# A change to a kernel

A Trainium2 kernel in raw Bass. Each change is traced through the code before it is run; then its result is given, and at the end why.

## The inputs

From the reference program:

~~~python
kernel_name = 'mk_decoder_preln_d2_seqx_r4_b05f59'
~~~

The reference program's inputs, by name, type and shape:

~~~text
x: float32 [8, 256, 512]
ctx_2048: float32 [8, 256, 512]
L0_attn_W_qkv: float32 [512, 1536]
L0_attn_W_o: float32 [512, 512]
L0_xattn_time_decay: float32 [512]
L0_xattn_time_first: float32 [512]
L0_ffn_weight: float32 [512, 512]
L1_attn_qkv_w: float32 [1536, 512]
L1_attn_proj_w: float32 [512, 512]
L1_attn_proj_b: float32 [512]
L1_xattn_wq: float32 [512, 512]
L1_xattn_bq: float32 [512]
L1_xattn_wkv: float32 [1024, 512]
L1_xattn_bkv: float32 [1024]
L1_xattn_wp: float32 [512, 512]
L1_xattn_bp: float32 [512]
L1_ffn_gate_w: float32 [512, 8]
L1_ffn_w0: float32 [8, 512, 1024]
L1_ffn_w1: float32 [8, 512, 1024]
L1_ffn_wo: float32 [8, 1024, 512]
L1_ffn_decoder_segment_ids: int32 [4, 512]
L1_ffn_decoder_positions: int32 [4, 512]
~~~

## The kernel

This version passes the check below. Parts that the changes do not touch are left out, as marked.

~~~python
from contextlib import ExitStack
import concourse.bass as bass
from concourse import mybir
import numpy as np
F32 = mybir.dt.float32
F32R = mybir.dt.float32r
BF16 = mybir.dt.bfloat16
I32 = mybir.dt.int32
U32 = mybir.dt.uint32
ALU = mybir.AluOpType
ACT = mybir.ActivationFunctionType
AX = mybir.AxisListType
P = 128
NB, T, D = 8, 256, 512
TT = T // P
NT = NB * TT
KT_D = D // P
# ... lines 18 to 23 left out
SLOT_TILES = NT * 2 + NE - 1
# ... lines 25 to 64 left out
class Chain:
    def __init__(self, eng, sem):
        self.eng, self.sem, self.n = eng, sem, 0
    def fresh(self):
        self.eng.sem_clear(self.sem)
        self.n = 0
# ... lines 71 to 74 left out
class Attention:
    T_LAG, V_LAG = 2, 3
    def __init__(self, name, sem, items, banded=False, causal=False):
# ... lines 78 to 82 left out
        for i in range(self.units):
            before, between, after = items.get(i, ((), (), ()))
# ... lines 85 to 88 left out
        self.place, self.lead, self.ahead = {}, [], [0, 0, 0]
# ... lines 90 to 100 left out
        self.free = [sem(f"{name}_work{k}_free") for k in range(3)]
# ... lines 102 to 106 left out
        self.probs_ready = sem(f"{name}_probs_ready")
        self.pv_done = sem(f"{name}_pv_done")
        self.on_ready = sem(f"{name}_on_ready")
        self.x_done = sem(f"{name}_x_done")
        if banded:
            self.edge_ready = sem(f"{name}_edge_ready")
            self.keys_ready = sem(f"{name}_keys_ready")
            self.biased = sem(f"{name}_biased")
# ... lines 115 to 119 left out
    def keys(self, t):
        if self.banded:
            return (0 if t == 0 else P - WIN), NK1
        return 0, (P * (t + 1) if self.causal else T)
# ... lines 124 to 127 left out
    def use(self, b, kind, index):
        off, bank, pos, ahead = self.place[(kind, index)]
        if isinstance(b, int) and b - off < 0:
            return ahead
        return (b - off) * self.per[bank] + self.ahead[bank] + pos
    def by_scalar(self, kind, index):
        if kind == "k":
            return not self.banded
        return kind in ("T0", "turn", "wx") or (kind == "x" and (index == 0 or self.causal))
    def bank(self, kind, index):
        return self.place[(kind, index)][1]
    def run(self, eng, order, work, pass_on, mine=lambda kind, index: True, head=None):
        for kind, index, _, _ in self.lead:
            if mine(kind, index):
                work(kind, index, 0)
        def batch(b):
            if head is not None:
                head(b)
            for i, step in enumerate(self.plan):
                if isinstance(b, int) and not any(0 <= b + op[2] < NB for s in self.plan[i:] for op in s):
                    return
                for kind, index, off, bank in order(b, i, step):
                    d = b + off
                    if not isinstance(b, int) or 0 <= d < NB:
                        work(kind, index, d)
                    elif bank is not None:
                        pass_on(kind, index, bank, self.use(d, kind, index))
        for b in range(self.reach):
            batch(b)
        with eng.Fori(self.reach, NB - 1) as b:
            batch(b)
# ... lines 159 to 166 stand in the diff
        self.stats_ready = sem("cross_stats_ready")
        self.rstd_ready = sem("cross_rstd_ready")
        self.xn_ready = sem("cross_xn_ready")
        self.scores_full = sem("cross_scores_full")
        self.scores_done = sem("cross_scores_done")
        self.turned_full = sem("cross_turned_full")
        self.probs_ready = sem("cross_probs_ready")
        self.pv_full = sem("cross_pv_full")
        self.pv_done = sem("cross_pv_done")
        self.on_ready = sem("cross_on_ready")
        self.x_done = sem("cross_x_done")
        self.biased = sem("cross_biased")
        self.q_scaled = sem("cross_q_scaled")
        self.q_high = sem("cross_q_high")
        self.q_low = sem("cross_q_low")
        self.k_high = sem("cross_k_high")
        self.k_low = sem("cross_k_low")
        self.top_high = sem("cross_top_high")
        self.top_low = sem("cross_top_low")
        self.top_rows = sem("cross_top_rows")
        self.ones_ready = sem("cross_ones_ready")
# ... lines 188 to 216 stand in the diff
        body(b, b + 1)
    body(NB - 1, None)
def over_steps(eng, step):
    pairs = (NB - 3) // 2
    with_number = lambda s: step(s, s % 2, s < NB, s + 1 < NB, 1 <= s <= NB, s >= 2)
# ... lines 222 to 224 left out
        for par in range(2):
            step(m * 2 + par, par, True, True, True, True)
    for s in range(2 * pairs + 2, NB + 2):
        with_number(s)
def decoder(nc, x_in, ctx_t, w_qkv0, w_o0, decay, first, w_ffn, w_qkv1, w_p1, b_p1, w_q, b_q, w_kv,
# ... lines 230 to 232 left out
    with ExitStack() as ctx:
# ... lines 234 to 241 left out
        X = sb("X", [P, NT, D])
        W_at = nc.sbuf_base
        W = sb("W", [P, 24576])
# ... lines 245 to 275 left out
        NEG_EXP, FIRST, BQ, BK, SWQ = 0, 4, 8, 12, 16
# ... lines 277 to 279 left out
        QT = area(scr, 2048, KT_D, T)
        V = area(scr, 5120, TT, D)
        KT = area(scr, 6144, 2, T)
# ... lines 283 to 294 left out
        QST = [parts_of(f"query_rows_{k}", W_at, 8192 + 4096 * k, NH0, T) for k in range(2)]
        KST = [parts_of(f"key_rows_{k}", scr_at, 4096 * k, NH0, T) for k in range(2)]
        cV = [[area(W, 16384 + 528 * (2 * k + n), NH0, DH0 + 1) for n in range(TT)] for k in range(2)]
        cV[1][1] = area(scr, 14080, NH0, DH0 + 1)
        QF = area(W, 17968, T)
# ... lines 300 to 306 left out
        QH, QL, KHi, KLo = (parts_of(n, scr_at, 12032 + 512 * k, 2, T)
# ... lines 308 to 365 left out
        def ln_stats(dve, ch, st, b):
            for t in range(TT):
                last = dve.bn_stats(stats[:, t, :], X[:, bass.ds(TT * b + t, 1), :].rearrange("p a d -> p (a d)"))
            ch.done(last)
            for t in range(TT):
                last = dve.bn_aggr(mv[:, t, :], stats[:, t, :])
            ch.done(last)
            ch.done(dve.tensor_scalar(veps, mv[:, :, 1], LN_EPS, None, ALU.add))
            dve.tensor_scalar(rstd.bitcast(I32), veps.bitcast(I32), -0.5, 1597463007.0, ALU.mult,
                              ALU.add).then_inc(st.stats_ready, 1)
        def ln_newton(pool, ch, st, b):
            pool.wait_ge(st.stats_ready, b + 1)
            for n in range(3):
                ch.done(pool.tensor_tensor(newton, rstd, rstd, ALU.mult))
                ch.done(pool.tensor_tensor(newton, newton, veps, ALU.mult))
                ch.done(pool.tensor_scalar(newton, newton, -0.5, 1.5, ALU.mult, ALU.add))
                last = pool.tensor_tensor(rstd, rstd, newton, ALU.mult)
                if n < 2:
                    ch.done(last)
            last.then_inc(st.rstd_ready, 1)
        def ln_apply(dve, st, b, t, xn=xn):
# ... lines 387 to 410 left out
        def dve_wkv(dve, ch, kind, n, b):
# ... lines 412 to 420 left out
            elif kind == "exponents":
                c = n
                if c == 0:
                    for t in range(TT):
                        bank = causal.bank("wx", t)
                        dve.wait_ge(causal.free[bank], causal.use(b, "wx", t) + 1)
# ... lines 427 to 433 left out
            elif kind == "limits" and n == 0:
                dve.tensor_scalar(E1B, Fb, 0.0, None, ALU.min)
                ch.done(dve.tensor_scalar(E2B, Fb, 0.0, None, ALU.max))
                dve.sem_inc(wkv["exps_in"], 1)
# ... lines 438 to 464 left out
            elif kind == "y":
                ch.done(dve.tensor_tensor(Vc, NUM, DEN, ALU.mult))
                dve.sem_inc(wkv["y_ready"], 1)
        def pool_wkv_values(pool, ch, b):
# ... lines 469 to 471 left out
            pool.sem_inc(wkv["ev_ready"], 1)
# ... lines 473 to 501 left out
        def pe_attention(pe, st, w_in, w_out):
            KH = KH0 if st.causal else KH1
            def copied(b, items, fill=None):
# ... lines 505 to 507 left out
                for bank in range(3):
                    mine = [(order, count) for k, order, count in counts if k == bank]
                    if mine:
                        count = max(mine, key=lambda x: x[0])[1]
                        if not (isinstance(count, int) and count == 0):
                            pe.wait_ge(st.free[bank], count)
            def turn_probs(b, u, k):
# ... lines 515 to 520 left out
                pe.wait_ge(st.probs_ready, b * st.units + (u + 1))
# ... lines 522 to 526 left out
            def scores(b, u):
                t, w, j, h0 = st.unit(u)
                k0, nk = st.keys(t)
                if t == 0 and h0 == 0:
                    copied(b, [("q", j)] if st.banded else [("q", j), ("k", j)])
                    if st.banded:
                        pe.wait_ge(st.keys_ready, b * KT_D + (j + 1))
                queries = QT[:, j, t * P:(t + 1) * P]
                if st.causal and t == 0:
                    last = pe.matmul(ps[:, 2 * (u % 2), :], queries, KH[:, j, 0:4, 0:P], start=True, stop=True)
                else:
                    for a in range(2):
                        h = h0 + 2 * a
                        keys = KH[:, j, h:h + 2, k0:k0 + nk]
                        o = ps[:, 2 * (u % 2) + a, 0:2 * nk]
                        last = pe.matmul(o, queries, keys, start=True, stop=not st.banded)
                        if st.banded:
                            last = pe.matmul(o, ident_b, outside[:, t, :, :].rearrange("p h k -> p (h k)"),
                                             start=False, stop=True)
                last.then_inc(st.scores_ready, 1)
            def values(b, u):
                t, w, j, h0 = st.unit(u)
                needed = [(f"T{k}", u) for k in range(len(st.blocks(t)))]
                if w == 0:
                    pe.wait_ge(st.on_ready, b * TT + (t + 1))
# ... lines 552 to 568 left out
            def turn(o, src):
                return pe_turn(pe, o, src, ident)
            def work(kind, n, b):
# ... lines 572 to 602 left out
                elif kind == "turn":
                    pe.wait_ge(st.on_ready, b * TT + (n + 2))
# ... lines 605 to 610 left out
            def pass_on(kind, n, bank, use):
                if use > 0:
                    pe.wait_ge(st.free[bank], use)
                pe.sem_inc(st.full[bank], 1)
            st.run(pe, lambda b, i, step: step, work, pass_on)
        def consumer(eng, st):
            def full(kind, n, b):
                eng.wait_ge(st.full[st.bank(kind, n)], st.use(b, kind, n) + 1)
                return ps[:, WORK + st.bank(kind, n), :]
            def pass_on(kind, n, bank, use):
                eng.wait_ge(st.full[bank], use + 1)
                eng.sem_inc(st.free[bank], 1)
            return full, pass_on
        def by_head(act, o, j):
            for r in range(4):
                g = slice(32 * r, 32 * r + 32)
                last = act.copy(KH0[g, j, r, :], o[g, 0:T])
            return last
        def act_attention(act, ch, st):
            KH = KH0 if st.causal else KH1
            full, pass_on = consumer(act, st)
            def exponentials(b, u):
# ... lines 633 to 639 left out
                last.then_inc(st.probs_ready, 1)
            def work(kind, n, b):
# ... lines 642 to 657 left out
                last.then_inc(st.free[st.bank(kind, n)], 1)
            def order(b, i, step):
                at = [op[0] for op in step].index("V")
                s = [op for op in step if op[0] == "S"]
                mine = [[op for op in part if st.by_scalar(*op[0:2])] for part in (step[:at], step[at:])]
# ... lines 663 to 666 left out
        def dve_attention(dve, ch, st):
            full, pass_on = consumer(dve, st)
            dve.sem_inc(st.on_ready, 1)
# ... lines 670 to 672 left out
            def maxima(b, u):
# ... lines 674 to 687 left out
                dve.tensor_reduce(negmax[:, u % 2, :], sp, AX.X, ALU.max, negate=True).then_inc(st.negmax_ready, 1)
            def normalise_out(b, t):
# ... lines 690 to 695 left out
                last.then_inc(st.on_ready, 1)
            def residual(b, t, o):
                xt = X[:, bass.ds(b * TT + t, 1), :].rearrange("p a d -> p (a d)")
                if not st.causal:
                    dve.wait_ge(st.biased, b * TT + (t + 1))
                ch.done(dve.tensor_tensor(xt, xt, o, ALU.add))
                dve.sem_inc(st.free[st.bank("proj", t)], 1)
                dve.sem_inc(st.x_done, 1)
            def work(kind, n, b):
# ... lines 705 to 720 left out
                scale = float(st.dh) ** -0.5
                if kind == "proj":
                    return residual(b, n, o)
                if kind == "wy":
                    xt = X[:, bass.ds(b * TT + n, 1), :].rearrange("p a d -> p (a d)")
                    ch.done(dve.tensor_tensor(xt, xt, o, ALU.add))
                    dve.sem_inc(st.free[st.bank(kind, n)], 1)
                    dve.sem_inc(wkv["x_done"], 1)
# ... lines 729 to 747 left out
                last.then_inc(st.free[st.bank(kind, n)], 1)
            PREP_AT = {(0, 5): [0], (0, 6): [1], (0, 7): [2], (1, 1): [3], (1, 2): [4], (1, 3): [5]}
            def order(b, i, step):
                mine = [op for op in step if op[0] == "S" or (op[0] == "V" and (op[1] + 1) % st.per_tile == 0)
                        or (op[3] is not None and not st.by_scalar(*op[0:2]))]
                mine = [("V", op[1] // st.per_tile, op[2], None) if op[0] == "V" else op for op in mine]
# ... lines 754 to 768 left out
                after = [op for op in mine if op in step[v + 1:]]
# ... lines 770 to 778 left out
        def pool_attention(pool, ch, st, bias_row=None):
            def add_bias(b):
                for t in range(TT):
                    pool.wait_ge(st.xn_ready, TT * b + t + 1)
                    xt = X[:, bass.ds(TT * b + t, 1), :].rearrange("p a d -> p (a d)")
                    pool.tensor_tensor(xt, xt, rowb[:, bias_row, :], ALU.add).then_inc(st.biased, 1)
            def causal_batch(b):
                ch.fresh()
                has = lambda d: not isinstance(d, int) or 0 <= d < NB
# ... lines 788 to 805 left out
            def keys_by_head(b, j, half):
                if half == 0:
                    pool.wait_ge(st.free[st.bank("k", j)], st.use(b, "k", j) + 1)
                for h in (4 * half, 4 * half + 2):
                    keys = KT[:, j % 2:j % 2 + 1, :].to_broadcast([P, 2, T])
# ... lines 811 to 817 left out
            def batch(b, nxt):
                ch.fresh()
                for u in range(st.units):
# ... lines 821 to 824 left out
                    if st.banded:
                        _, c, n = st.blocks(st.unit(u)[0])[1]
                        pool.wait_ge(st.probs_ready, b * st.units + (u + 1))
# ... lines 828 to 855 left out
        def fp8_round(dve, ch, src, tmp):
# ... lines 857 to 859 left out
            return dve.tensor_tensor(src, src, tmp, ALU.subtract)
        def through_fp8(dve, ch, src, tmp, top, inverse, n):
            ch.done(fp8_steps(dve, ch, src, top, inverse))
            ch.done(dve.tensor_tensor(src, src, over_block(inverse, n), ALU.mult))
            ch.done(fp8_round(dve, ch, src, tmp))
            return dve.tensor_tensor(src, src, over_block(top, n), ALU.mult)
        def pe_cross(pe):
            st = cross
            taken = lambda i, kind, n: pe.wait_ge(st.free[st.bank(kind, n)], st.use(i, kind, n) + 1)
            def fill(i, kind, n):
                use = st.use(i, kind, n)
                if not (isinstance(use, int) and use == 0):
                    pe.wait_ge(st.free[st.bank(kind, n)], use)
# ... lines 873 to 875 left out
            def scores(i, par, u):
                t, j = divmod(u, KT_D)
                if t == 0:
                    pe.wait_ge(st.rows[j], i * 96 + 96)
                if u >= 2:
                    pe.wait_ge(st.scores_done, i * 8 + (u - 1))
                elif not (isinstance(i, int) and i == 0):
                    pe.wait_ge(st.probs_ready, i * 8 + (u - 1))
                for h in range(4):
                    last = pe.matmul(ps[:, 2 * (u % 2) + h // 2, (h % 2) * T:(h % 2 + 1) * T],
                                     QST[par][0:ROWS, 4 * j + h, t * P:(t + 1) * P], KST[par][0:ROWS, 4 * j + h, :],
                                     start=True, stop=True)
# ... lines 888 to 897 stand in the diff
                for h in range(4):
                    c = (4 * (j % 2) + h) * (DH0 + 1)
                    for k in range(TT):
                        last = pe.matmul(ps[:, 6 + j // 2, c:c + DH0 + 1], cPT[:, k, 4 * j + h, t * P:(t + 1) * P],
                                         cV[par][k][:, 4 * j + h, :], start=(k == 0), stop=(k == TT - 1))
                if j % 2 == 1:
                    last.then_inc(st.pv_full, 1)
            def turned_scores(i, par, n):
                j, k = divmod(n, TT)
                if n == 0:
                    pe.wait_ge(st.top_rows, i * 32 + 32)
                if n >= 2:
                    pe.wait_ge(st.probs_ready, i * 8 + (n - 1))
                for h in range(4):
                    last = pe.matmul(ps[:, 2 * (n % 2) + h // 2, (h % 2) * T:(h % 2 + 1) * T],
                                     KST[par][0:ROWS + 2, 4 * j + h, k * P:(k + 1) * P], QST[par][0:ROWS + 2, 4 * j + h, :],
                                     start=True, stop=True)
                last.then_inc(st.turned_full, 1)
            def top(i):
                pe.wait_ge(st.scores_done, i * 8 + 8)
                o = fill(i, "top", 0)
                for t in range(TT):
# ... lines 920 to 926 stand in the diff
                taken(i, "turn", t)
                o = fill(i, "proj", t)
                done(i, "proj", t, pe_project(pe, o, lambda k: OTb[:, k, :], lambda k: WpI[:, k, :]))
# ... lines 930 to 934 left out
            def scale(i):
                o = fill(i, "scale", 0)
                for t in range(TT):
                    last = pe.matmul(o[:, t * P:(t + 1) * P], step_rows[:, t, :], ident, start=True, stop=True)
                done(i, "scale", 0, last)
            def queries(i, j):
                if j == 0:
                    taken(i, "x", 0)
                    taken(i, "x", 1)
                o = fill(i, "q", j)
                done(i, "q", j, pe_project(pe, o[:, 0:T], lambda k: WqI[:, k, j * P:(j + 1) * P], lambda k: xqT[:, k, :]))
            def keys(i, j):
                if j == 0:
                    pe.wait_ge(ctx_loaded, i * 16 + 32)
                    if isinstance(i, int) and i == -1:
                        pe.wait_ge(st.weights_ready, 1)
                o = fill(i, "k", j)
                done(i, "k", j, pe_project(pe, o[:, 0:T], lambda k: Wkv[:, k, j * P:(j + 1) * P], lambda k: CT[:, k, :]))
            def context_values(i, n):
# ... lines 954 to 995 stand in the diff
            return w.rearrange("p (j d h) -> p j h d", j=KT_D, h=4)
        def act_cross(act, ch):
            st = cross
            def full(i, kind, n):
                act.wait_ge(st.full[st.bank(kind, n)], st.use(i, kind, n) + 1)
                return ps[:, WORK + st.bank(kind, n), :]
            def taken(kind, n, last):
                last.then_inc(st.free[st.bank(kind, n)], 1)
            def blocks(o):
                return o.bitcast(BF16)[:, 0:D].rearrange("p (k n) -> p k n", k=KT_D)
            def rows_out(i, j):
                if j >= 2:
                    act.wait_ge(st.rows[j - 2], i * 96 + 192)
                elif not (isinstance(i, int) and i == -1):
                    act.wait_ge(st.rows[j + 2], i * 96 + 96)
            def key_high(i, j):
                o = full(i, "k", j)
                rows_out(i, j)
                act.activation(KHi[:, j % 2, :], o[:, 0:T], ACT.Identity, bias=col[:, BK + j:BK + j + 1]
                               ).then_inc(st.k_high, 1)
            def query_high(i, j):
                act.wait_ge(st.q_scaled, i * 4 + (j + 5))
                if not (isinstance(i, int) and i == -1 and j == 0):
                    act.wait_ge(st.q_low, i * 4 + (j + 4))
                rows_out(i, j)
                bias, scale = col[:, BQ + j:BQ + j + 1], float(DH0) ** -0.5
                act.activation(QF, QF1[j % 2], ACT.Identity, bias=bias, scale=scale)
                act.activation(QH[:, j % 2, :], QF1[j % 2], ACT.Identity, bias=bias, scale=scale).then_inc(st.q_high, 1)
            def probs(i, n):
                j, k = divmod(n, TT)
                act.wait_ge(st.turned_full, i * 8 + (n + 1))
                act.activation(cPT[:, k, 4 * j:4 * j + 4, :], ps[:, 2 * (n % 2):2 * (n % 2) + 2, :].rearrange("p a (h q) -> p (a h) q", h=2),
                               ACT.Exp).then_inc(st.probs_ready, 1)
# ... lines 1029 to 1060 stand in the diff
                last = act.copy(by_channel(Wkv[:, k, 0:D]), raw[:, k, :].rearrange("p (j h d) -> p j h d", j=KT_D, h=4))
            last.then_inc(st.weights_ready, 1)
            st.over(act, step)
        def dve_cross(dve, ch):
            st = cross
            def full(i, kind, n):
                dve.wait_ge(st.full[st.bank(kind, n)], st.use(i, kind, n) + 1)
                return ps[:, WORK + st.bank(kind, n), :]
            def taken(kind, n, last):
                last.then_inc(st.free[st.bank(kind, n)], 1)
            def maxima(i, u):
                t, j = divmod(u, KT_D)
                dve.wait_ge(st.scores_full, i * 8 + (u + 1))
                dve.tensor_reduce(negtop[:, t, 4 * j:4 * j + 4],
                                  ps[:, 2 * (u % 2):2 * (u % 2) + 2, :].rearrange("p a (h k) -> p a h k", h=2),
                                  AX.X, ALU.max, negate=True).then_inc(st.scores_done, 1)
            def normalise(i, t, half):
                dve.wait_ge(st.pv_full, i * 4 - 3 + (2 * t + half))
                o = ps[:, 6 + half, 0:8 * (DH0 + 1)].rearrange("p (h d) -> p h d", h=8)
                ch.done(dve.reciprocal(crinv, o[:, :, DH0]))
                ch.done(dve.tensor_tensor(cOn[:, half * D // 2:(half + 1) * D // 2].rearrange("p (h d) -> p h d", h=8), o[:, :, 0:DH0],
                                          crinv.rearrange("p (h o) -> p h o", o=1).to_broadcast([P, 8, DH0]), ALU.mult))
                dve.sem_inc(st.pv_done, 1)
            def quantise_out(i, t):
                row = cOn.rearrange("p (o d) -> p o d", o=1)
                int8_steps(dve, ch, row, step_o[:, t:t + 1], step_s)
                in_int8(dve, ch, row, OQ.rearrange("p (o d) -> p o d", o=1), step_s, 1).then_inc(st.on_ready, 1)
            def quantise_x(b):
# ... lines 1089 to 1091 left out
                int8_steps(dve, ch, cxn, step_x, step_r)
                ch.done(in_int8(dve, ch, cxn, XQ, step_r, TT))
                for t in range(TT):
                    last = dve.tensor_scalar(step_rows[:, t, :], ones, step_x[:, t:t + 1], None, ALU.mult)
# ... lines 1096 to 1103 stand in the diff
                ch.done(dve.tensor_tensor(xt, xt, cOs, ALU.add))
                dve.sem_inc(st.x_done, 1)
            def top_low(i):
                o = ps[0:NH0, WORK + st.bank("top", 0), 0:T]
                dve.wait_ge(st.top_high, i + 1)
                ch.done(dve.tensor_tensor(TOPL[0:NH0, :], o, TOPH[0:NH0, :].bitcast(F32), ALU.subtract))
                dve.sem_inc(st.free[st.bank("top", 0)], 1)
                dve.sem_inc(st.top_low, 1)
# ... lines 1112 to 1123 stand in the diff
                dve.wait_ge(st.k_high, i * 4 + (j + 5))
                ch.done(dve.scalar_tensor_tensor(out=KLo[:, j % 2, :], in0=o, scalar=col[:, BK + j:BK + j + 1],
                                                 in1=KHi[:, j % 2, :].bitcast(F32), op0=ALU.add, op1=ALU.subtract))
                dve.sem_inc(st.free[st.bank("k", j)], 1)
                dve.sem_inc(st.k_low, 1)
            def context_values(i, par, n):
                o = full(i, "v", n)
# ... lines 1131 to 1163 stand in the diff
            ln_stats(dve, ch, st, 0)
            quantise_x(0)
            st.over(dve, step)
            ch.fresh()
        def pool_cross(pool, ch):
            st = cross
# ... lines 1170 to 1186 stand in the diff
                    last = pool.memset(cV[k][n][:, :, DH0:DH0 + 1], 1.0)
            ch.done(last)
            for k in range(2):
                ch.done(pool.memset(KST[k][ROWS:ROWS + 2, :, :].bitcast(F32), 1.0))
            pool.sem_inc(st.ones_ready, 1)
            ch.fresh()
            ln_newton(pool, ch, st, 0)
            st.over(pool, step)
        def sp_cross(sp):
            st = cross
            def by_head(tile, k):
                return tile[:, k, :].bitcast(F32)
# ... lines 1199 to 1223 stand in the diff
            for h in range(4):
                for dst, src in ((BQ, b_q), (BK, b_k), (SWQ, step_w[:, 0, 0, :])):
                    sp.dma_start(col[h:P:4, dst:dst + 4], src[DH0 * h:DH0 * (h + 1), :]).then_inc(st.columns, 16)
            st.over(sp, step)
# ... lines 1228 to 1247 left out
        def dve_prep_int8(dve, ch, w, part):
# ... lines 1249 to 1256 left out
            else:
                ch.done(dve.tensor_scalar(raw, raw, -127.0, ROUND, ALU.max, ALU.add))
                dve.tensor_scalar(out, raw, ROUND, None, ALU.subtract).then_inc(prep_ready[w + 1], 1)
# ... lines 1260 to 1308 left out
        def dve_linear(dve, ch):
            def step(s, par, own, following, before, behind):
                x = lin_x[par]
                blocks = x.rearrange("p a (b c) -> p (a b) c", c=P)
                top, inverse = lin_steps[par]
                ch.fresh()
                if own:
# ... lines 1316 to 1320 left out
                    fp8_steps(dve, ch, blocks, top, inverse).then_inc(lin["steps_ready"], 1)
                if following:
                    ln_stats(dve, ch, lin_norm, s + 1)
                if behind:
                    for t in range(TT):
                        dve.wait_ge(lin["out_ready"], TT * (s - 2) + t + 1)
                        xt = X[:, bass.ds(TT * (s - 2) + t, 1), :].rearrange("p a d -> p (a d)")
                        dve.tensor_tensor(xt, xt, ps[:, t, :], ALU.add).then_inc(lin["x_done"], 1)
# ... lines 1329 to 1343 left out
        def act_linear(act):
            def step(s, par, own, following, before, behind):
                x = lin_x[par]
                top, inverse = lin_steps[par]
# ... lines 1348 to 1369 left out
        def pe_linear(pe):
            def turn(b, par, t):
# ... lines 1372 to 1431 left out
        def dve_route(dve, ch):
# ... lines 1433 to 1460 left out
            dve.wait_ge(r["logits_ready"], NB)
# ... lines 1462 to 1467 left out
            dve.tensor_tensor(gate_tmp[:, 0, :], best[:, :, 1], best[:, :, 0], ALU.subtract).then_inc(r["gate_in"], 1)
# ... lines 1469 to 1584 left out
        UPS, DOWNS, RING = 2 * KT_D, KT_M // 2, 6
        CHUNKS = UPS + DOWNS
# ... lines 1587 to 1622 left out
        def chunks(i, known):
            out = []
            for c in range(CHUNKS):
# ... lines 1626 to 1631 left out
                before = (i - 1) * CHUNKS + (UPS + c - c0)
# ... lines 1633 to 1641 left out
        def pe_experts(pe):
# ... lines 1643 to 1661 left out
            def step(i, par, known):
                for c, slot, before in chunks(i, known):
# ... lines 1664 to 1673 left out
                    pe.wait_ge(ex["chunk_low"], before + 1)
# ... lines 1675 to 1689 left out
            pe.sem_inc(ex["chunk_used"], RING)
            turn_rows(0, 0)
            over_tiles(pe, step)
        def act_experts(act):
            def high(out, o):
                return act.copy(out, o)
            def load_rows(i, par):
                act.dma_start(XS[:, par, :], rows_dram[bass.ds(i * P, P), :]).then_inc(rows_in[par], 16)
# ... lines 1698 to 1709 left out
            def store_y(i):
                act.wait_ge(ex["y_ready"], i + 2)
                act.dma_start(y_dram[bass.ds(i * P, P), :], YS).then_inc(y_out, 16)
# ... lines 1713 to 1715 left out
            def step(i, par, known):
                first, last = known and i == 0, known and i == SLOT_TILES
# ... lines 1718 to 1721 left out
                for c, slot, before in chunks(i, known):
# ... lines 1723 to 1725 left out
                    act.wait_ge(ex["chunk_used"], before + 1)
# ... lines 1727 to 1746 left out
        def dve_experts(dve):
            def rows_low(i):
                dve.wait_ge(ex["xt_high"], i + 1)
                dve.tensor_tensor(XST[:, 1, :, :], ps[:, XBANK, :].rearrange("p (k n) -> p k n", k=KT_D),
                                  XST[:, 0, :, :].bitcast(F32), ALU.subtract).then_inc(ex["xt_low"], 1)
# ... lines 1752 to 1756 left out
            def hidden_low(i):
                dve.wait_ge(ex["ht_high"], i + 1)
                dve.tensor_tensor(HT[:, 1, :, :], ps[:, HBANK:HBANK + 2, :].rearrange("p a (k n) -> p (a k) n", n=P),
                                  HT[:, 0, :, :].bitcast(F32), ALU.subtract).then_inc(ex["ht_low"], 1)
            def step(i, par, known):
                first, last = known and i == 0, known and i == SLOT_TILES
                off = weights_at(dve, i, known)
                for c, slot, before in chunks(i, known):
                    dve.wait_ge(ex["chunk_high"], before + 1)
                    dve.tensor_tensor(ring[slot][:, 1, :], chunk_of_weights(off[c >= UPS], c),
                                      ring[slot][:, 0, :].bitcast(F32), ALU.subtract).then_inc(ex["chunk_low"], 1)
# ... lines 1768 to 1793 left out
        def dve_combine(dve, ch):
# ... lines 1795 to 1801 left out
            for n in range(NT):
                if n % 4 == 0:
                    dve.wait_ge(gathered_high[n // 4], 64)
                dve.scalar_tensor_tensor(out=X[:, n, :], in0=HIGH_Y[:, n, :], scalar=pair_gates[:, 1, n:n + 1],
                                         in1=X[:, n, :], op0=ALU.mult, op1=ALU.add).then_inc(combined, 1)
# ... lines 1807 to 1972 left out
~~~

## The check

Each version is built for the chip and then run in the instruction-level simulator with its race detector on. The run must end, and the outputs must be finite and agree with the reference within bounds. A version can fail by a data race, a semaphore race, a deadlock, NaN or inf, wrong values, a read of memory that it has not written, or a refusal by the build. The simulator fills memory that was never written with NaN and refuses most reads of bytes that still belong to an earlier tile.

## Change 1, to the kernel above

~~~diff
--- before.py
+++ after.py
@@ -159,8 +159,8 @@
         for b in range(NB - 1, NB + self.reach):
             batch(b)
 class Cross:
-    A = (("turn", 0), ("x", 0), ("scale", 0), ("q", 0), ("q", 1), ("q", 2), ("q", 3), ("turn", 1), ("v", 0))
-    B = (("proj", 0), ("x", 1), ("top", 0), ("k", 0), ("k", 1), ("k", 2), ("k", 3), ("proj", 1), ("v", 1))
+    A = (("x", 0), ("scale", 0), ("turn", 1), ("proj", 1), ("k", 1), ("k", 2), ("turn", 0), ("k", 3), ("proj", 0))
+    B = (("x", 1), ("q", 0), ("k", 0), ("q", 1), ("q", 2), ("top", 0), ("q", 3), ("v", 0), ("v", 1))
     def __init__(self, sem):
         self.full = [sem(f"cross_work{k}_full") for k in range(2)]
         self.free = [sem(f"cross_work{k}_free") for k in range(2)]
@@ -188,29 +188,28 @@
         self.columns = sem("cross_columns")
         self.weights_ready = sem("cross_weights_ready")
         self.rows = [sem(f"cross_rows_{j}") for j in range(KT_D)]
-    def has(self, i, kind):
+    def has(self, i, kind, n=0):
         if not isinstance(i, int):
             return True
-        if kind in ("turn", "proj"):
-            return 1 <= i <= NB
-        if kind in ("top", "S", "ST"):
-            return 0 <= i < NB
-        return -1 <= i <= NB - 2
+        first, last = {("turn", 0): (1, NB), ("proj", 0): (1, NB), ("turn", 1): (2, NB + 1), ("proj", 1): (2, NB + 1),
+                       ("values", 0): (1, NB), ("top", 0): (0, NB - 1), ("probs", 0): (0, NB - 1),
+                       ("probs", 1): (1, NB)}.get((kind, n), (-1, NB - 2))
+        return first <= i <= last
     def bank(self, kind, n):
         return 0 if (kind, n) in self.A else 1
     def use(self, i, kind, n):
         if not isinstance(i, int):
-            return i * 9 + (self.use(1, kind, n) - 9)
+            return i * 9 + (self.use(2, kind, n) - 18)
         mine = self.B if self.bank(kind, n) else self.A
-        before = sum(self.has(j, item[0]) for j in range(-1, i) for item in mine)
-        return before + sum(self.has(i, item[0]) for item in mine[:mine.index((kind, n))])
+        before = sum(self.has(j, *item) for j in range(-1, i) for item in mine)
+        return before + sum(self.has(i, *item) for item in mine[:mine.index((kind, n))])
     def over(self, eng, step):
         for i in (-1, 0, 1):
             step(i, i % 2)
         with eng.Fori(1, NB // 2 - 1) as m:
             for par in range(2):
                 step(m * 2 + par, par)
-        for i in (NB - 2, NB - 1, NB):
+        for i in range(NB - 2, NB + 2):
             step(i, i % 2)
 def over_batches(eng, body):
     with eng.Fori(0, NB - 1) as b:
@@ -888,10 +887,8 @@
                 last.then_inc(st.scores_full, 1)
             def values(i, par, u):
                 t, j = divmod(u, KT_D)
-                if u == 0:
-                    pe.wait_ge(st.probs_ready, i * 8)
-                    for n in range(TT):
-                        taken(i - 2, "v", n)
+                if t == 0:
+                    pe.wait_ge(st.probs_ready, i * 8 + (2 * j - 6))
                 first = isinstance(i, int) and i == 1
                 if u % 2 == 0 and not (first and t == 0):
                     pe.wait_ge(st.pv_done, i * 4 - 5 + u // 2)
@@ -920,7 +917,7 @@
                     last = pe.transpose(o[0:NH0, t * P:(t + 1) * P], negtop[:, t, :], ident)
                 done(i, "top", 0, last)
             def turn_out(i, t):
-                pe.wait_ge(st.on_ready, i * 2 + (t - 1))
+                pe.wait_ge(st.on_ready, i * 2 - (t + 1))
                 o = fill(i, "turn", t)
                 done(i, "turn", t, pe_turn(pe, o.bitcast(BF16), OQ, ident_b))
             def project_out(i, t):
@@ -954,42 +951,60 @@
                 o = fill(i, "v", n)
                 done(i, "v", n, pe_project(pe, o, lambda k: CT[:, k, n * P:(n + 1) * P], lambda k: Wkv[:, k, D:2 * D]))
             def step(i, par):
-                now, ahead, behind = st.has(i, "S"), st.has(i, "q"), st.has(i, "turn")
-                for u in range(8):
-                    if behind and u == 6:
-                        turn_out(i, 0)
-                    if now:
-                        scores(i, par, u)
-                    if behind:
-                        values(i, 1 - par, u)
-                        if u == 7:
-                            project_out(i, 0)
+                now, ahead, behind, late = st.has(i, "top"), st.has(i, "q"), st.has(i, "values"), st.has(i, "probs", 1)
+                before = 1 - par
+                if late:
+                    turned_scores(i - 1, before, 4)
+                if behind:
+                    values(i, before, 0)
                 if ahead:
                     turn_x(i, 0)
                     turn_x(i, 1)
                     scale(i)
+                if late:
+                    turned_scores(i - 1, before, 5)
+                if ahead:
+                    queries(i, 0)
+                if st.has(i, "turn", 1):
+                    turn_out(i, 1)
+                if late:
+                    turned_scores(i - 1, before, 6)
+                if behind:
+                    values(i, before, 1)
+                if ahead:
+                    keys(i, 0)
+                if late:
+                    turned_scores(i - 1, before, 7)
+                if st.has(i, "proj", 1):
+                    project_out(i, 1)
+                for u in range(2, 6):
+                    if now:
+                        scores(i, par, 2 * u - 4)
+                    if behind:
+                        values(i, before, u)
+                    if now:
+                        scores(i, par, 2 * u - 3)
+                    if ahead and u % 2 == 0:
+                        queries(i, u // 2)
+                    if ahead and u % 2 == 1:
+                        keys(i, u // 2)
                 if now:
                     top(i)
+                if behind:
+                    values(i, before, 6)
+                    turn_out(i, 0)
                 if ahead:
-                    for j in range(2):
-                        queries(i, j)
-                        keys(i, j)
-                for n in range(8):
+                    queries(i, 3)
+                    keys(i, 3)
+                if behind:
+                    values(i, before, 7)
+                for n in range(4):
                     if now:
                         turned_scores(i, par, n)
-                    if ahead and n in (0, 2):
-                        queries(i, 2 + n // 2)
-                    if ahead and n in (1, 3):
-                        keys(i, 2 + n // 2)
-                    if behind and n == 4:
-                        turn_out(i, 1)
-                    if n == 5:
-                        if behind:
-                            project_out(i, 1)
-                        if ahead:
-                            context_values(i, 0)
-                    if ahead and n == 6:
-                        context_values(i, 1)
+                    if ahead and n % 2 == 0:
+                        context_values(i, n // 2)
+                    if behind and n == 1:
+                        project_out(i, 0)
             pe.wait_ge(st.ones_ready, 1)
             st.over(pe, step)
         def by_channel(w):
@@ -1029,32 +1044,43 @@
             def out_turned(i, t):
                 taken("turn", t, act.copy(OTb, blocks(full(i, "turn", t))))
             def step(i, par):
-                now, ahead, behind = st.has(i, "S"), st.has(i, "q"), st.has(i, "turn")
-                if behind:
-                    out_turned(i, 0)
+                now, ahead, late = st.has(i, "top"), st.has(i, "q"), st.has(i, "probs", 1)
+                if late:
+                    probs(i - 1, 4)
                 if ahead:
                     for t in range(TT):
                         taken("x", t, act.copy(xqT[:, :, t * P:(t + 1) * P], blocks(full(i, "x", t))))
                     if not (isinstance(i, int) and i == -1):
                         act.wait_ge(st.q_scaled, i * 4 + 4)
                     taken("scale", 0, act.copy(step_cols, full(i, "scale", 0)[:, 0:T]))
+                if late:
+                    probs(i - 1, 5)
+                if st.has(i, "turn", 1):
+                    out_turned(i, 1)
+                if ahead:
+                    query_high(i, 0)
+                if late:
+                    probs(i - 1, 6)
+                if ahead:
+                    key_high(i, 0)
+                if late:
+                    probs(i - 1, 7)
+                if ahead:
+                    for j in (1, 2):
+                        query_high(i, j)
+                        key_high(i, j)
                 if now:
                     act.copy(TOPH[0:NH0, :], full(i, "top", 0)[0:NH0, 0:T]).then_inc(st.top_high, 1)
+                if st.has(i, "turn", 0):
+                    out_turned(i, 0)
                 if ahead:
-                    for j in range(2):
-                        query_high(i, j)
-                        key_high(i, j)
-                for n in range(8):
-                    if now:
+                    query_high(i, 3)
+                    key_high(i, 3)
+                if now:
+                    for n in range(4):
                         probs(i, n)
-                    if ahead and n in (0, 2):
-                        query_high(i, 2 + n // 2)
-                    if ahead and n in (1, 3):
-                        key_high(i, 2 + n // 2)
-                    if behind and n == 4:
-                        out_turned(i, 1)
+            ch.fresh()
             raw = area(W, 0, KT_D, D)
-            ch.fresh()
             act.wait_ge(s_w2, 16 * 3)
             ch.done(act.copy(raw, Wkv[:, :, 0:D]))
             for k in range(KT_D):
@@ -1096,8 +1122,8 @@
                 last.then_inc(st.xn_ready, 1)
             def residual(i, t):
                 o = full(i, "proj", t)
-                xt = X[:, bass.ds(i * TT + (t - TT), 1), :].rearrange("p a d -> p (a d)")
-                dve.wait_ge(st.biased, i * TT + (t - 1))
+                xt = X[:, bass.ds(i * TT - (t + 2), 1), :].rearrange("p a d -> p (a d)")
+                dve.wait_ge(st.biased, i * TT - (t + 1))
                 ch.done(dve.scalar_tensor_tensor(out=cOs, in0=o, scalar=step_o[:, t:t + 1], in1=rowb[:, SWP, :],
                                                  op0=ALU.mult, op1=ALU.mult))
                 dve.sem_inc(st.free[st.bank("proj", t)], 1)
@@ -1112,12 +1138,12 @@
             def query(i, j):
                 o = full(i, "q", j)
                 if j == 0:
-                    dve.wait_ge(st.free[0], st.use(i, "scale", 0) + 1)
+                    dve.wait_ge(st.free[st.bank("scale", 0)], st.use(i, "scale", 0) + 1)
                 if not (isinstance(i, int) and i == -1 and j < 2):
                     dve.wait_ge(st.q_high, i * 4 + (j + 3))
                 ch.done(dve.scalar_tensor_tensor(out=QF1[j % 2], in0=o[:, 0:T], scalar=col[:, SWQ + j:SWQ + j + 1],
                                                  in1=step_cols, op0=ALU.mult, op1=ALU.mult))
-                dve.sem_inc(st.free[0], 1)
+                dve.sem_inc(st.free[st.bank("q", j)], 1)
                 dve.sem_inc(st.q_scaled, 1)
             def key_low(i, j):
                 o = ps[:, WORK + st.bank("k", j), 0:T]
@@ -1131,33 +1157,47 @@
                 taken("v", n, dve.tensor_tensor(cV[1 - par][n][:, :, 0:DH0], o.rearrange("p (h d) -> p h d", h=NH0),
                                                 rowb[:, BV, :].rearrange("p (h d) -> p h d", h=NH0), ALU.add))
             def step(i, par):
-                now, ahead, behind = st.has(i, "S"), st.has(i, "q"), st.has(i, "turn")
-                after = not isinstance(i, int) or -2 <= i <= NB - 3
+                now, ahead, behind = st.has(i, "top"), st.has(i, "q"), st.has(i, "values")
+                after = not isinstance(i, int) or i <= NB - 3
                 ch.fresh()
+                if ahead:
+                    query(i, 0)
+                if behind:
+                    normalise(i, 0, 0)
+                if ahead:
+                    key_low(i, 0)
+                if st.has(i, "proj", 1):
+                    residual(i, 1)
                 for u in range(8):
                     if now:
                         maxima(i, u)
-                    if behind and u % 2 == 1:
-                        normalise(i, u // 4, u // 2 % 2)
-                        if u % 4 == 3:
-                            quantise_out(i, u // 4)
-                if after:
-                    ln_stats(dve, ch, st, i + 2)
-                if behind:
-                    residual(i, 0)
+                    if ahead and u in (1, 5):
+                        query(i, 1 + u // 5)
+                    if after and u == 1:
+                        ln_stats(dve, ch, st, i + 2)
+                    if behind and u in (3, 5):
+                        normalise(i, u // 4, 1 - u // 4)
+                    if ahead and u in (3, 7):
+                        key_low(i, 1 + u // 7)
+                    if behind and u == 3:
+                        quantise_out(i, 0)
                 if now:
                     top_low(i)
                 if ahead:
-                    for j in range(KT_D):
-                        query(i, j)
-                        key_low(i, j)
+                    query(i, 3)
+                    key_low(i, 3)
+                if behind:
+                    normalise(i, 1, 1)
+                if ahead:
+                    context_values(i, par, 0)
+                if behind:
+                    residual(i, 0)
+                if ahead:
+                    context_values(i, par, 1)
+                if behind:
+                    quantise_out(i, 1)
                 if after:
                     quantise_x(i + 2)
-                if behind:
-                    residual(i, 1)
-                if ahead:
-                    for n in range(TT):
-                        context_values(i, par, n)
             ch.fresh()
             dve.wait_ge(st.columns, 16 * 12)
             ch.done(dve.tensor_scalar(col[:, BQ:BQ + 4], col[:, BQ:BQ + 4], float(DH0) ** -0.5, None, ALU.mult))
@@ -1170,17 +1210,17 @@
             def step(i, par):
                 ch.fresh()
                 if st.has(i, "q"):
+                    for j in range(KT_D):
+                        pool.wait_ge(st.q_high, i * 4 + (j + 5))
+                        pool.tensor_tensor(QL[:, j % 2, :], QF, QH[:, j % 2, :].bitcast(F32), ALU.subtract
+                                           ).then_inc(st.q_low, 1)
+                    if not (isinstance(i, int) and i == NB - 2):
+                        ln_newton(pool, ch, st, i + 2)
                     for t in range(TT):
                         if t == 0:
                             pool.wait_ge(st.xn_ready, i + 2)
                         xt = X[:, bass.ds(i * TT + (TT + t), 1), :].rearrange("p a d -> p (a d)")
                         pool.tensor_tensor(xt, xt, rowb[:, BP, :], ALU.add).then_inc(st.biased, 1)
-                    if not (isinstance(i, int) and i == NB - 2):
-                        ln_newton(pool, ch, st, i + 2)
-                    for j in range(KT_D):
-                        pool.wait_ge(st.q_high, i * 4 + (j + 5))
-                        pool.tensor_tensor(QL[:, j % 2, :], QF, QH[:, j % 2, :].bitcast(F32), ALU.subtract
-                                           ).then_inc(st.q_low, 1)
             ch.fresh()
             for k in range(TT):
                 for n in range(TT):
@@ -1199,25 +1239,24 @@
             def rows(dst, par, r, j):
                 return dst[par][32 * r:32 * r + 32, 4 * j:4 * j + 4, :].bitcast(F32)
             def step(i, par):
+                if st.has(i, "q"):
+                    for j in range(KT_D):
+                        sp.wait_ge(st.q_high, i * 4 + (j + 5))
+                        for r in (0, 2):
+                            sp.dma_start(rows(QST, 1 - par, r, j), by_head(QH, j % 2)).then_inc(st.rows[j], 16)
+                        sp.wait_ge(st.k_high, i * 4 + (j + 5))
+                        for r in (0, 1):
+                            sp.dma_start(rows(KST, 1 - par, r, j), by_head(KHi, j % 2)).then_inc(st.rows[j], 16)
+                        sp.wait_ge(st.q_low, i * 4 + (j + 5))
+                        sp.dma_start(rows(QST, 1 - par, 1, j), by_head(QL, j % 2)).then_inc(st.rows[j], 16)
+                        sp.wait_ge(st.k_low, i * 4 + (j + 5))
+                        sp.dma_start(rows(KST, 1 - par, 2, j), by_head(KLo, j % 2)).then_inc(st.rows[j], 16)
                 if st.has(i, "top"):
                     sp.wait_ge(st.top_high, i + 1)
                     sp.dma_start(QST[par][ROWS:ROWS + 1, :, :].bitcast(F32), TOPH[0:NH0, :].bitcast(F32)).then_inc(st.top_rows, 16)
                     sp.wait_ge(st.top_low, i + 1)
                     sp.dma_start(QST[par][ROWS + 1:ROWS + 2, :, :].bitcast(F32), TOPL[0:NH0, :].bitcast(F32)).then_inc(st.top_rows, 16)
-                if not st.has(i, "q"):
-                    return
-                for j in range(KT_D):
-                    sp.wait_ge(st.q_high, i * 4 + (j + 5))
-                    for r in (0, 2):
-                        sp.dma_start(rows(QST, 1 - par, r, j), by_head(QH, j % 2)).then_inc(st.rows[j], 16)
-                    sp.wait_ge(st.k_high, i * 4 + (j + 5))
-                    for r in (0, 1):
-                        sp.dma_start(rows(KST, 1 - par, r, j), by_head(KHi, j % 2)).then_inc(st.rows[j], 16)
-                    sp.wait_ge(st.q_low, i * 4 + (j + 5))
-                    sp.dma_start(rows(QST, 1 - par, 1, j), by_head(QL, j % 2)).then_inc(st.rows[j], 16)
-                    sp.wait_ge(st.k_low, i * 4 + (j + 5))
-                    sp.dma_start(rows(KST, 1 - par, 2, j), by_head(KLo, j % 2)).then_inc(st.rows[j], 16)
-                if not (isinstance(i, int) and i == NB - 2):
+                if not isinstance(i, int) or i < NB - 2:
                     sp.wait_ge(st.full[st.bank("v", 1)], st.use(i, "v", 1) + 1)
                     sp.dma_start(CT, ctx_t[:, bass.ds(i + 2, 1)].rearrange("p o k n -> p (o k) n")).then_inc(ctx_loaded, 16)
             sp.dma_start(CT, ctx_t[:, 0]).then_inc(ctx_loaded, 16)
~~~

### Trace

1. Hunks in order, with NB=8 and TT=2.
 - `Cross.A/B`: new fill order for the two work PSUM banks.
 - `has`, `use`, `over`: per-item ranges, symbolic base step 2, steps now -1..9.
 - `values`: the `taken(i - 2, "v", n)` wait goes and `probs_ready` is waited per j.
 - `turn_out`: new `on_ready` count.
 - PE and ACT `step`: reordered, with `turned_scores`/`probs` 4..7 moved one step later.
 - `residual`: new X tile and `biased` count. `query` uses `st.bank`.
 - DVE `step` reordered. Pool does `QL`, then Newton, then bias. SP moves rows before top rows, and the CT load is guarded by `i < NB - 2`.

2. Bank order. PE fills, for a middle step:
 - x0, x1, scale, q0, turn1, k0, proj1, q1, k1, q2, k2, top, turn0, q3, k3, v0, proj0, v1.
 - Bank 0: x0, scale, turn1, proj1, k1, k2, turn0, k3, proj0. This equals `A`.
 - Bank 1: x1, q0, k0, q1, q2, top, q3, v0, v1. This equals `B`.
 - The symbolic form `i * 9 + (self.use(2, kind, n) - 18)` needs 9 items per bank on steps 2..5. Every range covers 2..6, so the bases at 2 and 6 agree.

3. Do `turned_scores(i - 1, before, 4..7)` read rows that SP is overwriting? SP writes `QST[1 - par]`, the same buffer, by j, after `q_high`.
 - ACT raises `q_high` 0 after probs 5 of i-1. Group 0 was read by turned scores 0 and 1, long done.
 - Group 2 (turned 4, 5) is written after `query_high(i, 2)`, and group 3 (turned 6, 7) after `query_high(i, 3)`. Both follow probs 7 on ACT, which waits `turned_full`.
 - The top rows of that buffer are next written in step i+1. Closed.

4. Score banks 0..3.
 - Turned 4 waits probs_ready (i-1)*8+3, which is probs 2, same banks. Turned 7 waits probs 5.
 - `scores(i, par, 0)` waits i*8-1, probs 6 of i-1. Scores 1 waits i*8, probs 7.
 - Turned 0 follows `top`, which waits `scores_done` i*8+8, so all maxima have read. Closed.

5. `values`, probabilities side.
 - `i * 8 + (2 * j - 6)` at i=1 gives 2, 4, 6, 8. Probs n=2j+k for j are complete at 2j+2 of batch 0, which agrees.
 - `cPT` is overwritten by probs(i, 0), which waits turned 0. PE issues that after values 7, and the Trainium skill says matmuls start and complete in program order. Closed.

6. `values`, V side: with `taken(i - 2, "v", n)` gone, what orders the DVE write of `cV`?
 - Batch i-1's V is written in step i-2. Bank 1's first fill in step i-1, x1, waits all earlier frees, v0 and v1 included.
 - For i=8, step 7 has no x, but `fill(7, "top", 0)` waits the same complete count. For i=1, step 0 has x1. Closed.
 - The overwrite of `cV[1 - par]` waits v full, issued after values 7. Closed.

7. `pv_full` and `pv_done`.
 - DVE normalises (0,0), then at u=3 (0,1), at u=5 (1, 1-1=0), then (1,1). At i=1 the counts are 1, 2, 3, 4.
 - PE waits i*4-5+u//2: i=2 gives 3, 4, 5, 6 for u=0, 2, 4, 6, each the previous reader of that bank. Closed.

8. Output quantising.
 - `on_ready` waits: turn 0 at i=1 is 1. Turn 1 at i=2 is 2, the second quantise of step 1.
 - `OQ`: `quantise_out(i, 1)` follows `residual(i, 0)`, which waits proj0, after turn0 read `OQ`. `quantise_out(i, 0)` follows `residual(i, 1)`. Closed.
 - `OTb`: turn0 on ACT waits a full count beyond proj1, and the next turn1 one beyond proj0. Closed.

9. `residual`.
 - t=0: tile 2i-2, batch i-1. t=1: tile 2i-3, batch i-2 tile 1.
 - `biased` waits are 2i-1 and 2i-2, matching 2b+t+1. Step 9 handles tile 15 with a wait of 16, and Pool's last bias (step 6) reaches 16.
 - `x_done` stays in tile order: 0 in step 1, then 1 and 2 in step 2. Total 16.

10. Deadlock walk, middle step.
 - PE turned 4, values 0, x0, x1 and scale need only the previous step. ACT's scale copy waits q_scaled i*4+4, also previous.
 - q0 needs x1 freed by ACT. turn1 needs scale freed. Turned 6 needs probs 4. k0 needs query 0.
 - DVE normalise(0,0) needs values 1, issued before k0. Key_low 0 and residual 1 follow k0 and proj1.
 - Scores 3 needs maxima 1. k1 needs residual 1. Scores 5 needs maxima 3. q2 needs query 1.
 - DVE normalise(1,0) at u=5 needs values 5, which follows scores 6 (maxima 4). Scores 7 needs maxima 5, placed before it.
 - top needs maxima 7 and query 2. turn0 needs key_low 2, which follows maxima 7; k2 is issued before top. No cycle.
 - q3 needs `top_low`, which needs ACT's top copy. ACT reaches that after k2, whose `rows_out` needs rows[0] from SP: available.
 - Turned 0 needs the top rows. SP first sends rows 3, needing q3 and k3, both issued earlier on PE. Then v0, proj0 (k3 freed) and v1 (v0 freed, before residual 0 on DVE). No cycle.

11. Single buffers.
 - `TOPH` is rewritten in step i+1 after probs(i, 0), which follows PE's `top_rows` wait. `TOPL` follows `top_high`.
 - `QF1[j % 2]` keeps its i*4+j+3 wait. `KLo` and `QL` follow `rows_out` through `k_high` and `q_high`.
 - `xqT`: ACT's next x copy waits a PE turn issued after queries 3.

12. Pool and layer norm.
 - `ln_stats(i + 2)` at u=1 overwrites `rstd` after `quantise_x(i + 1)` on DVE in the previous step. Newton is awaited before quantise_x, and Pool reaches it once q3 is high, which depends on nothing later on DVE.
 - The bias waits xn_ready i+2, reached by step i-1's quantise. Step -1 runs stats for 1 and step 5 for 7, and Newton is skipped at 6. Matched.

13. CT.
 - Loads occur for i=-1..5, batches 1..7, after v1 of step i. Keys wait i*16+32: 16 at i=-1. At steps 7..9 `i < NB - 2` is false. Closed.

14. Does `cOs` share bytes with `cOn`? `residual(i, 0)` now runs while `cOn` still awaits `quantise_out(i, 1)`, and queries overlap `cOn` too. The addresses are in omitted lines, as are later-phase waits that may name cross semaphores. Nothing printed shows an overlap.

15. Weighing.
 - No printed count, order or buffer fails. The riskiest new access is turned scores 4..7 reading the buffer being refilled, closed by ACT's probs 7 preceding `query_high(i, 3)`, with group 2 likewise.
 - The remaining risk is hidden aliasing of the DVE scratch areas. The forecast is a pass.

Verdict before the run: it passes the check (chance of passing: 82 in 100).

### Result

The version passed the check. It also gave the right result on a Trainium2 chip.

## Why change 1 passed

A near version failed with a data race:

~~~text
RaceCondition: Single-core race (core 0)
READ(W) without proper synchronization with prior op WRITE(W) which is DVE instruction #1759, but this READ is only synchronized with DVE instructions through #1758.
Prior Instruction I-6816 : DVE TensorTensor wait:S[cross_work1_full]>=18 out=[dt.float32@W_set+16384:[[24576, 128], [33, 16], [1, 32]]] in=[dt.float32@ps_set+2560:[[4096, 128], [1, 512]], dt.float32@rowb_set+1024:[[3072, 128], [1, 512]]] op=AluOpType.add  update:S[cross_work1_free]++1
[cut]
~~~

From that version to this one (the hunks that bear on the fault; 4 others are left out):

~~~diff
--- before.py
+++ after.py
@@ -160,6 +160,6 @@
             batch(b)
 class Cross:
-    A = (("x", 0), ("scale", 0), ("turn", 1), ("q", 1), ("k", 1), ("k", 2), ("k", 3), ("top", 0), ("v", 1))
-    B = (("x", 1), ("q", 0), ("k", 0), ("proj", 1), ("q", 2), ("q", 3), ("v", 0), ("turn", 0), ("proj", 0))
+    A = (("x", 0), ("scale", 0), ("turn", 1), ("proj", 1), ("k", 1), ("k", 2), ("turn", 0), ("k", 3), ("proj", 0))
+    B = (("x", 1), ("q", 0), ("k", 0), ("q", 1), ("q", 2), ("top", 0), ("q", 3), ("v", 0), ("v", 1))
     def __init__(self, sem):
         self.full = [sem(f"cross_work{k}_full") for k in range(2)]
@@ -987,10 +985,8 @@
                     if now:
                         scores(i, par, 2 * u - 3)
-                    if ahead and u in (3, 4):
-                        queries(i, u - 1)
-                    if ahead and u < 5:
-                        keys(i, u - 1)
-                    if ahead and u == 5:
-                        context_values(i, 0)
+                    if ahead and u % 2 == 0:
+                        queries(i, u // 2)
+                    if ahead and u % 2 == 1:
+                        keys(i, u // 2)
                 if now:
                     top(i)
@@ -999,10 +995,13 @@
                     turn_out(i, 0)
                 if ahead:
-                    context_values(i, 1)
+                    queries(i, 3)
+                    keys(i, 3)
+                if behind:
+                    values(i, before, 7)
                 for n in range(4):
                     if now:
                         turned_scores(i, par, n)
-                    if behind and n == 0:
-                        values(i, before, 7)
+                    if ahead and n % 2 == 0:
+                        context_values(i, n // 2)
                     if behind and n == 1:
                         project_out(i, 0)
@@ -1173,26 +1172,28 @@
                     if now:
                         maxima(i, u)
-                    if u == 1:
-                        if ahead:
-                            key_low(i, 1)
-                        if after:
-                            ln_stats(dve, ch, st, i + 2)
-                    if u in (3, 5):
-                        if behind:
-                            normalise(i, u // 4, 1 - u // 4)
-                        if ahead:
-                            query(i, u // 2 + 1)
-                            key_low(i, u // 2 + 1)
-                        if behind and u == 3:
-                            quantise_out(i, 0)
-                if ahead:
-                    context_values(i, par, 0)
+                    if ahead and u in (1, 5):
+                        query(i, 1 + u // 5)
+                    if after and u == 1:
+                        ln_stats(dve, ch, st, i + 2)
+                    if behind and u in (3, 5):
+                        normalise(i, u // 4, 1 - u // 4)
+                    if ahead and u in (3, 7):
+                        key_low(i, 1 + u // 7)
+                    if behind and u == 3:
+                        quantise_out(i, 0)
                 if now:
                     top_low(i)
                 if ahead:
+                    query(i, 3)
+                    key_low(i, 3)
+                if behind:
+                    normalise(i, 1, 1)
+                if ahead:
+                    context_values(i, par, 0)
+                if behind:
+                    residual(i, 0)
+                if ahead:
                     context_values(i, par, 1)
                 if behind:
-                    normalise(i, 1, 1)
-                    residual(i, 0)
                     quantise_out(i, 1)
                 if after:
~~~

The weak point is `cV`, which has two buffers. In step i PE `values` reads `cV[1 - par]`, and DVE `context_values` overwrites the same buffer with batch i+1. In the near version DVE's only guard against values 6 and 7 is its wait on the full count of the v fill, since its `normalise` calls ahead of the first v write wait for `pv_full` only up to values 5. That wait covers only matmuls issued before the v projection; the Trainium skill says matmuls complete in program order. Here `values(i, before, 7)` precedes `context_values(i, n // 2)`, so both v waits cover all eight `values`. DVE's `normalise(i, 1, 1)`, which waits for the `pv_full` of values 7, now also stands ahead of both v writes, a second guard.

The near version issued `context_values(i, 0)` at `u == 5`, ahead of values 6 and 7. Its bank 1 held six fills in each of steps -1 and 0. In step 1, v0 has five before it, so its wait is 18, exactly the message's `S[cross_work1_full]>=18`. The output `W_set+16384` is `cV[0][0]`, and `ps_set+2560` is work bank 1. The cut message does not name the reader; it is likely values 6 of step 1. Its last DVE ordering comes from `top`, which waits for the eighth maxima. That maxima directly precedes `context_values(i, par, 0)` on DVE, which fits #1758 against #1759. Values 7 followed turn0's wait for that write, so it would read batch 2's V (not run on its own).

The trace in hindsight. Step 6 decided it: "The overwrite of `cV[1 - par]` waits v full, issued after values 7" is the very order the near version lacked. It did not name the second guard, the `pv_full` wait of `normalise(i, 1, 1)`. Step 15 named turned scores 4..7 as riskiest instead; that access is closed too. One clause of step 10 is false without harm: scale needs more than the previous step, since its fill of bank 0 waits for ACT to free x0 in the same step. Step 14 left possible overlap of `cOs` and `cOn`, and later waits on cross semaphores, to omitted lines. The pass shows no overlap that the simulator's race detector or the value check objects to, and the chip run gave the right result. Step 12 leaned on omitted lines for where `quantise_x` waits for Newton.

To carry over. When a matmul fill is moved in a software pipeline and its full count is the consumer's only guard for overwriting an operand buffer, check that every matmul reading the old contents is still issued before that fill.
